# A change to a kernel

A Trainium2 kernel in raw Bass. Each change is traced through the code before it is run; then its result is given, and at the end why.

## The inputs

From the reference program:

~~~python
kernel_name = 'mk_vit_tower_d1_tok_img768_r4_e442e7'
~~~

The reference program's inputs, by name, type and shape:

~~~text
x: float32 [64, 3, 224, 224]
L0_tok_W: float32 [192, 768]
L0_tok_b: float32 [192]
L0_attn_qkv_w: float32 [576, 192]
L0_attn_qkv_b: float32 [576]
L0_attn_ln_g: float32 [192]
L0_attn_ln_b: float32 [192]
L0_ffn_W1: float32 [8, 768, 192]
L0_ffn_b1: float32 [8, 768]
L0_ffn_W2: float32 [8, 192, 768]
L0_ffn_b2: float32 [8, 192]
L0_ffn_Wr1: float32 [192, 192]
L0_ffn_br1: float32 [192]
L0_ffn_Wr2: float32 [8, 192]
L0_ffn_br2: float32 [8]
~~~

## The kernel

This version passes the check below. Parts that the changes do not touch are left out, as marked.

~~~python
from contextlib import ExitStack
import concourse.bass as bass
from concourse import mybir
F32 = mybir.dt.float32
F16 = mybir.dt.float16
BF16 = mybir.dt.bfloat16
U32 = mybir.dt.uint32
ALU = mybir.AluOpType
ACT = mybir.ActivationFunctionType
AX = mybir.AxisListType
P = 128
IMAGES = 64
TOKENS = 196
DIM = 192
HI = DIM - P
PATCH_DIM = 768
PCH = PATCH_DIM // P
HEADS = 12
HEAD_DIM = 16
HG = 4
GROUPS = HEADS // HG
ROWS = 2 * HEAD_DIM
HALF = TOKENS // 2
PAIR = 2
PAIRS = IMAGES // PAIR
COLS = PAIR * TOKENS
TILES = PAIR * 2
STEPS = GROUPS * PAIR
ALL_STEPS = PAIRS * STEPS
BETA = 0.2
EPS = 1e-5
SCALE = HEAD_DIM ** -0.5
PW = TOKENS + 2
BODY_PAIRS = 2
BODY_STEPS = BODY_PAIRS * STEPS
BODIES = PAIRS // BODY_PAIRS
EXPERTS = 8
HIDDEN = 768
FCH = HIDDEN // P
UNITS = FCH // 2
GT = 256
GTILES = GT // P
FGROUPS = IMAGES * TOKENS // GT
EU = EXPERTS * UNITS
LAG = 2
MID = 4
def wait(eng, sem, value):
    if not isinstance(value, int) or value > 0:
        eng.wait_ge(sem, value)
class Step:
    def __init__(self, body, kk, ahead):
        k = kk + ahead
        self.s = body * BODY_STEPS + k
        self.pair = body * BODY_PAIRS + k // STEPS
        self.there = not isinstance(body, int) or 0 <= self.s < ALL_STEPS
        self.q = (k // STEPS) % 2
        self.odd = k % 2
        self.group = k % GROUPS
        self.image = (k // GROUPS) % PAIR
        self.first = k % STEPS == 0
        self.before = body + (k // STEPS) // 2
class Pair:
    def __init__(self, body, kk, ahead):
        k = kk // STEPS + ahead
        self.u = body * BODY_PAIRS + k
        self.there = not isinstance(body, int) or 0 <= self.u < PAIRS
        self.q = k % 2
        self.before = body + k // 2
def run_bodies(eng, step):
    step(0, -1)
    for kk in range(BODY_STEPS):
        step(0, kk)
    with eng.Fori(1, BODIES - 1) as body:
        for kk in range(BODY_STEPS):
            step(body, kk)
    for kk in range(BODY_STEPS + 2):
        step(BODIES - 1, kk)
def attention_phase(nc, x_t, w_tok, w_qk_a, w_qk_b, w_v_a, w_v_b, b_tok, b_qk, b_v, ln_cols, row_consts, ident_in,
                    h_dram, att_dram):
    ctx = ExitStack()
    with ctx:
        def sb(name, shape, dt=F32):
            return ctx.enter_context(nc.sbuf_tensor(name, shape, dt))
        def ps(name, shape, dt=F32):
# ... lines 85 to 87 left out
        wtok = sb("wtok", [P, PCH, DIM])
        wqk_a = sb("wqk_a", [P, 2 * GROUPS, P])
        wqk_b = sb("wqk_b", [HI, 2 * GROUPS, P])
        wv_a = sb("wv_a", [P, DIM])
        wv_b = sb("wv_b", [HI, DIM])
        btok = sb("btok", [HALF, DIM])
        bqk = sb("bqk", [P, 2 * GROUPS])
        bq_scaled = sb("bq_scaled", [P, GROUPS])
        bv = sb("bv", [HALF, DIM])
        lnc = sb("lnc", [P, 4])
        rowc = sb("rowc", [P, 2 + HG])
        ident = sb("ident", [P, P])
# ... lines 100 to 105 left out
        x_buf = [sb(f"x_buf{i}", [P, PCH, COLS]) for i in range(2)]
# ... lines 107 to 111 left out
        xn = sb("xn", [HALF, TILES, DIM])
        xt_a = sb("xt_a", [P, COLS])
        xt_b = sb("xt_b", [HI, COLS])
        padded = sb("padded", [P, 2 * GROUPS * PAIR, PW])
# ... lines 116 to 133 left out
        p_bank = [ps(f"p_bank{i}", [P, 512]) for i in range(2)]
# ... lines 135 to 138 left out
        x_in = [sem(f"x_in{i}") for i in range(2)]
        p_ready = [sem(f"p_ready{i}") for i in range(2)]
# ... lines 141 to 146 left out
        xn_ready = sem("xn_ready")
        xt_a_ready = sem("xt_a_ready")
        xt_b_ready = sem("xt_b_ready")
        v_ready = sem("v_ready")
        padded_ready = sem("padded_ready")
        beside_ready = sem("beside_ready")
        qk_ready = sem("qk_ready")
# ... lines 154 to 162 left out
        max_rows_ready = sem("max_rows_ready")
        t_ready = sem("t_ready")
        probs_ready = sem("probs_ready")
        o_ready = sem("o_ready")
# ... lines 167 to 171 left out
        LOADS = [(wtok, w_tok), (wqk_a, w_qk_a), (wqk_b, w_qk_b), (wv_a, w_v_a), (wv_b, w_v_b), (btok, b_tok),
                 (bqk, b_qk), (bv, b_v), (lnc, ln_cols), (rowc, row_consts), (ident, ident_in)]
        STACKED = 16 * 4 * HG
        USES = 6
        CONSTS = 10 + HG + 2
        block = ctx.enter_context(nc.Block())
        @block.sync
        def _(sp):
            for dst, src in LOADS:
                sp.dma_start(dst[:], src).then_inc(weights_in, 16)
            def load_x(pr):
                if pr.there:
                    wait(sp, p_ready[1], USES * (pr.u - 2) + 1)
                    sp.dma_start(x_buf[pr.q][:], x_t[bass.ds(pr.u, 1)].rearrange("o p c n -> (o p) c n")
# ... lines 186 to 191 stand in the diff
                    order = ((qk_hi, qk_lo, qk_hi, qk_lo), (qk_hi, qk_hi, qk_lo, qk_lo))[which]
                    for r, part in enumerate(order):
                        for hh in range(HG):
                            sp.dma_start(dst[32 * r:32 * r + 32, hh::HG, :],
                                         part[32 * hh:32 * hh + 32, tiles, :].rearrange("p (g i) n -> p g (i n)",
                                                                                      i=PAIR)
                                         ).then_inc((q_stacked, k_stacked)[which], 16)
            def rows(dram, pr):
                return dram[bass.ds(pr.u, 1)].rearrange("o c p e -> p (o c) e")
            def store_h(pr):
                if pr.there:
                    sp.wait_ge(h_ready, 2 * pr.u + 2)
                    sp.dma_start(rows(h_dram, pr), h_buf[:]).then_inc(h_stored, 16)
            def store_att(pr):
                if pr.there:
                    sp.wait_ge(att_ready, (pr.u + 1) * STEPS)
                    sp.dma_start(rows(att_dram, pr), att[pr.q][:]).then_inc(att_stored[pr.q], 16)
            def step(body, kk):
                k = kk % STEPS
                if kk == -1:
                    load_x(Pair(0, 0, 0))
                    load_x(Pair(0, 0, 1))
                    store_h(Pair(0, 0, 0))
# ... lines 215 to 228 stand in the diff
            for i in range(2):
                sp.wait_ge(att_stored[i], 16 * PAIRS // 2)
        @block.tensor
# ... lines 232 to 285 stand in the diff
                    pe.wait_ge(max_rows_ready, min(st.s + 3, ALL_STEPS) if isinstance(st.s, int) else st.s + 3)
                    wait(pe, att_ready, st.s)
                    for u in range(2):
                        last = nc.tensor.transpose(m_bank[0:HALF, u * P:(u + 1) * P],
                                                   mixed[st.odd][:, u * HALF:(u + 1) * HALF], ident[:])
                    last.then_inc(back_ready, 1)
# ... lines 292 to 303 stand in the diff
                            last = nc.tensor.matmul(s_bank[hh % 2][0:HALF, u, 0:TOKENS],
# ... lines 305 to 314 stand in the diff
                            out = t_bank[hh % 2][0:HALF, v, 0:TOKENS]
                            nc.tensor.matmul(out, k_stack[st.q][:, head, head_cols(st, v)],
                                             q_stack[st.q][:, head, head_cols(st)], start=True, stop=False)
                            last = nc.tensor.matmul(out, max_sel[:, hh, :],
                                                    max_rows[st.odd][:].rearrange("p u n -> p (u n)"),
                                                    start=False, stop=True)
                        last.then_inc(t_ready, 1)
            def mix(st):
                if st.there:
                    pe.wait_ge(probs_ready, HG * (st.s + 1))
                    if st.first:
                        pe.wait_ge(v_ready, PAIR * (st.pair + 1))
                    wait(pe, mixed_ready, st.s)
                    for v in range(2):
                        for hh in range(HG):
                            last = nc.tensor.matmul(o_bank[32 * hh:32 * hh + 32, 0:TOKENS],
                                                    v_buf[st.q][:, 2 * st.image + v, HG * st.group + hh, :],
                                                    probs[st.odd][:, hh, v, :], start=(v == 0), stop=(v == 1))
                    last.then_inc(o_ready, 1)
            def transpose_max(st):
                if st.there:
                    pe.wait_ge(max_parts_ready, st.s + 1)
                    wait(pe, att_ready, st.s - 2)
                    for u in range(2):
# ... lines 339 to 369 stand in the diff
            for i in range(2):
                nc.vector.memset(v_buf[i][:], 0.0).then_inc(consts_set, 1)
                nc.vector.memset(max_parts[i][:], 0.0).then_inc(consts_set, 1)
            nc.vector.memset(padded[:], 0.0).then_inc(consts_set, 1)
# ... lines 374 to 379 left out
            dve.wait_ge(weights_in, 16 * len(LOADS))
            for hh in range(HG):
                nc.vector.tensor_copy(max_sel[:, hh, :], rowc[:, 2 + hh:3 + hh].to_broadcast([P, HALF])
                                      ).then_inc(consts_set, 1)
# ... lines 384 to 395 stand in the diff
                    nc.vector.tensor_copy(parts[:, :, :, 0], row_max[st.odd][:]).then_inc(max_hi_ready, 1)
                    dve.wait_ge(max_hi_ready, st.s + 1)
                    nc.vector.tensor_tensor(parts[:, :, :, 1], row_max[st.odd][:], parts[:, :, :, 0], ALU.subtract
                                            ).then_inc(max_parts_ready, 1)
            def normalise(st):
                if st.there:
                    dve.wait_ge(back_ready, st.s + 1)
                    wait(dve, att_ready, st.s)
                    if st.first:
                        wait(dve, att_stored[st.q], 16 * st.before)
                    nc.vector.reciprocal(recip[:], back_tr[:, :, :, HEAD_DIM:HEAD_DIM + 1]).then_inc(recip_ready, 1)
                    dve.wait_ge(recip_ready, st.s + 1)
                    width = HG * HEAD_DIM
                    out = att[st.q][:, 2 * st.image:2 * st.image + 2, st.group * width:(st.group + 1) * width]
                    nc.vector.tensor_tensor(out.rearrange("p u (h d) -> p u h d", h=HG),
# ... lines 411 to 413 left out
            def take_h(pr, half):
                if pr.there:
                    dve.wait_ge(p_ready[half], USES * pr.u + 1)
                    if half == 0:
                        wait(dve, h_stored, 16 * pr.u)
                        wait(dve, xn_ready, pr.u)
                    h2 = h_buf[:, 2 * half:2 * half + 2, :]
                    nc.vector.tensor_tensor(h2, p_bank[half][0:HALF, 0:2 * DIM].rearrange("p (c e) -> p c e", c=2),
                                            btok[:].unsqueeze(1).to_broadcast([HALF, 2, DIM]), ALU.add
                                            ).then_inc(h_ready, 1)
                    dve.wait_ge(h_ready, 2 * pr.u + half + 1)
                    for c in (2 * half, 2 * half + 1):
                        nc.vector.bn_stats(stats[:, c, :], h_buf[:, c, :]).then_inc(stats_ready, 1)
                    if half == 1:
                        dve.wait_ge(stats_ready, TILES * (pr.u + 1))
                        wait(dve, rstd_ready, pr.u)
                        nc.vector.memset(spacer[:], 0.0)
                        for c in range(TILES):
                            nc.vector.bn_aggr(meanvar[:, c, :], stats[:, c, :]).then_inc(meanvar_ready, 1)
            def layernorm(pr):
                if pr.there:
                    dve.wait_ge(rstd_ready, pr.u + 1)
                    wait(dve, xt_b_ready, pr.u)
                    for c in range(TILES):
                        ins = nc.vector.tensor_scalar(xn[:, c, :], h_buf[:, c, :], meanvar[:, c, 0:1], rstd[:, c:c + 1],
                                                      ALU.subtract, ALU.mult)
                    ins.then_inc(xn_ready, 1)
            def take_xt_a(pr):
                if pr.there:
                    dve.wait_ge(p_ready[0], USES * pr.u + 2)
                    nc.vector.tensor_scalar(xt_a[:], p_bank[0][:, 0:COLS], lnc[:, 0:1], lnc[:, 1:2], ALU.mult, ALU.add
                                            ).then_inc(xt_a_ready, 1)
            def take_v(pr):
# ... lines 447 to 453 stand in the diff
                            bv[:].rearrange("p (h d) -> p h d", h=HEADS).unsqueeze(1)
                            .to_broadcast([HALF, 2, HEADS, HEAD_DIM]), ALU.add).then_inc(v_ready, 1)
            def add_tilde(pr, which):
                if pr.there:
                    tiles = slice(which * GROUPS * PAIR, (which + 1) * GROUPS * PAIR)
                    dve.wait_ge(beside_ready, 2 * pr.u + which + 1)
                    wait(dve, lo_ready, 2 * pr.u + which - 1)
# ... lines 461 to 500 stand in the diff
            def copy_mixed(st):
                if st.there:
                    act.wait_ge(o_ready, st.s + 1)
                    wait(act, back_ready, st.s - 1)
                    nc.scalar.copy(mixed[st.odd][:], o_bank[:, 0:TOKENS]).then_inc(mixed_ready, 1)
            def copy_max_rows(st):
                if st.there:
                    act.wait_ge(max_tr_ready, st.s + 1)
                    wait(act, t_ready, HG * (st.s - 1))
                    nc.scalar.copy(max_rows[st.odd][:], max_tr[:, :, 0:HALF]).then_inc(max_rows_ready, 1)
            def take_xt_b(pr):
                if pr.there:
# ... lines 513 to 557 stand in the diff
            pool.wait_ge(consts_set, CONSTS)
            def inverse_deviation(pr):
                if pr.there:
                    pool.wait_ge(meanvar_ready, TILES * (pr.u + 1))
# ... lines 562 to 567 left out
                    wait(pool, xn_ready, pr.u)
                    nc.gpsimd.tensor_tensor(rstd[:], var_eps[1][:], minus_half[:], ALU.pow).then_inc(rstd_ready, 1)
            def add_beside(pr, which):
                if pr.there:
                    tiles = slice(which * GROUPS * PAIR, (which + 1) * GROUPS * PAIR)
                    pool.wait_ge(padded_ready, 2 * GROUPS * pr.u + GROUPS * (which + 1))
                    wait(pool, qk_ready, 2 * pr.u + which - 1)
                    nc.gpsimd.tensor_tensor(beside[:, tiles, :], padded[:, tiles, 0:TOKENS], padded[:, tiles, 2:PW],
                                            ALU.add).then_inc(beside_ready, 1)
            def take_low(pr, which):
                if pr.there:
                    tiles = slice(which * GROUPS * PAIR, (which + 1) * GROUPS * PAIR)
                    pool.wait_ge(hi_ready, 2 * pr.u + which + 1)
                    wait(pool, (q_stacked, k_stacked)[which], STACKED * pr.u)
                    nc.gpsimd.tensor_tensor(qk_lo[:, tiles, :], qk[:, tiles, :], qk_hi[:, tiles, :], ALU.subtract
                                            ).then_inc(lo_ready, 1)
            def step(body, kk):
                k = kk % STEPS
                if kk == -1:
                    first = Pair(0, 0, 0)
                    inverse_deviation(first)
                    add_beside(first, 0)
                    add_beside(first, 1)
# ... lines 591 to 602 stand in the diff
                 ident_in, b1_parts, out):
    ctx = ExitStack()
    with ctx:
        def sb(name, shape, dt=F32):
# ... lines 607 to 614 left out
        w1l_b = sb("w1l_b", [HI + 3, EXPERTS, HIDDEN], BF16)
        w2h = sb("w2h", [P, EXPERTS, FCH, DIM], BF16)
        w2l = sb("w2l", [P, EXPERTS, FCH, DIM], BF16)
# ... lines 618 to 631 left out
        ident = sb("ident2", [P, P])
# ... lines 633 to 642 left out
        xn = sb("xn2", [P, GTILES, 2, P])
# ... lines 644 to 683 left out
        xn_ready = sem("xn_ready2")
# ... lines 685 to 705 left out
        YU = 1 + EXPERTS
# ... lines 707 to 721 left out
        def _(sp):
            sp.dma_start(b1_rows[:], b1).then_inc(b1_in, 16)
            for dst, src in SMALL:
                sp.dma_start(dst[:], src).then_inc(small_in, 16)
            def load_rows(body, q):
                g = 2 * body + q
                if in_range(g):
                    wait(sp, y_ready, g - 1)
                    sp.dma_start(h_in[q][:], rows(h_dram, g)).then_inc(rows_in[q], 16)
                    sp.dma_start(a_in[q][:], rows(att_dram, g)).then_inc(rows_in[q], 16)
            def load_expert(e):
                if e >= 2:
                    sp.wait_ge(w_lo_ready, 3 * (e - 1))
                i = e % 2
                sp.dma_start(stage_a[i][:], w1_a[:, e]).then_inc(stage_in[i], 16)
                sp.dma_start(stage_b[i][:], w1_b[:, e]).then_inc(stage_in[i], 16)
                sp.dma_start(stage_2[i][:], w2[:, e]).then_inc(stage_in[i], 16)
            load_expert(0)
            load_expert(1)
            sp.wait_ge(b1_parts_ready, 5)
            sp.dma_start(b1_parts.rearrange("r (c f) -> c r f", f=P), b1_split[:]).then_inc(b1_parts_stored, 16)
            sp.wait_ge(b1_parts_stored, 16)
            sp.dma_start(w1l_b[HI:HI + 3].rearrange("r e f -> r (e f)"), b1_parts).then_inc(bias_in, 16)
# ... lines 745 to 748 left out
            def group(body, q):
# ... lines 750 to 752 left out
                sp.wait_ge(ye_taken, YU * (g + 1))
                sp.dma_start(rows(out, g), acc[q][:]).then_inc(out_stored[q], 16)
            run_groups(sp, group)
            sp.wait_ge(out_stored[0], 16 * ((FGROUPS + 1) // 2))
            sp.wait_ge(out_stored[1], 16 * (FGROUPS // 2))
        @block.tensor
        def _(pe):
            pe.wait_ge(small_in, 16 * len(SMALL))
            pe.wait_ge(bias_in, 16)
            def transpose_x(body, q):
                g = 2 * body + q
                if in_range(g):
                    pe.wait_ge(xn_ready, g + 1)
                    wait(pe, routed, ROUTE_OPS * (g - 1) + 1)
                    for b in range(2):
                        for j in range(GTILES):
                            last = nc.tensor.transpose(x_bank[:, b, j * P:(j + 1) * P], xn[:, j, b, :], ident[:])
                    last.then_inc(xt_ps_ready, 1)
            def router_hidden(body, q):
                g = 2 * body + q
                if in_range(g):
                    pe.wait_ge(xt_ready, g + 1)
                    wait(pe, gate_t_ready, g)
                    for b, (f0, nf) in enumerate(((0, P), (P, HI))):
                        nc.tensor.matmul(r_bank[0:nf, b, :], r1_a[:, f0:f0 + nf], xt[:, 0, :], start=True, stop=False)
                        last = nc.tensor.matmul(r_bank[0:nf, b, :], r1_b[:, f0:f0 + nf], xt[0:HI, 1, :], start=False,
                                                stop=True)
                    last.then_inc(r1_ready, 1)
            def router_scores(body, q):
                g = 2 * body + q
                if in_range(g):
                    pe.wait_ge(rh_ready, 2 * (g + 1))
                    pe.wait_ge(xh_ready, 3 * (g + 1))
                    for j in range(GTILES):
# ... lines 787 to 789 left out
                        last = nc.tensor.matmul(x_bank[:, 0, j * 8:(j + 1) * 8], rh[0:HI, 1, cols], r2_b[:],
                                                start=False, stop=True)
                    last.then_inc(score_ps_ready, 1)
            def transpose_gates(body, q):
                g = 2 * body + q
                if in_range(g):
                    pe.wait_ge(gate_ready, g + 1)
                    for j in range(GTILES):
                        last = nc.tensor.transpose(r_bank[0:EXPERTS, 0, j * P:(j + 1) * P], gate[q][:, j, :], ident[:])
                    last.then_inc(gate_ps_ready, 1)
            def gated_bias(g, q):
                pe.wait_ge(gate_t_ready, g + 1)
                use, bank = YU * g, y_bank[q * YU % 2]
                wait(pe, ye_taken, use - 1)
                for j in range(GTILES):
                    last = nc.tensor.matmul(bank[:, j, 0:DIM], gate_t[:, j * P:(j + 1) * P], b2_sb[:], start=True,
                                            stop=True)
                last.then_inc(ye_ready, 1)
            def hidden(g, q, n):
# ... lines 809 to 816 left out
                for c in range(2):
# ... lines 818 to 823 left out
                    last = nc.tensor.matmul(o, w1l_b[:, e, f], xe[q][:], start=False, stop=True)
                last.then_inc(mid_ready, 1)
            def project(g, q, n):
                e, c0 = n // UNITS, 2 * (n % UNITS)
                use, bank = YU * g + 1 + e, y_bank[(q * YU + 1 + e) % 2]
# ... lines 829 to 831 left out
                for j in range(GTILES):
                    cols = slice(j * P, (j + 1) * P)
                    for c in range(2):
                        first = n % UNITS == 0 and c == 0 and j == 0
# ... lines 836 to 841 left out
                        last = nc.tensor.matmul(o, ml[n % MID][:, c, cols], w2h[:, e, c0 + c, :], start=False,
                                                stop=end, skip_group_check=True)
                last.then_inc(mixed_in, 1)
# ... lines 845 to 871 left out
        def _(dve):
            def b1_split_op(ins, n):
                ins.then_inc(b1_parts_ready, 1)
# ... lines 875 to 903 left out
            def layernorm(body, q):
                g = 2 * body + q
                if in_range(g):
                    dve.wait_ge(rstd_ready, g + 1)
                    wait(dve, xt_ps_ready, g)
                    for j in range(GTILES):
                        for b, f0, c0, nf in ((0, 0, 0, P), (1, P, 0, HI), (1, P, HI, HI)):
                            last = nc.vector.tensor_scalar(xn[:, j, b, c0:c0 + nf], y_buf[q][:, j, f0:f0 + nf],
                                                           meanvar[:, j, 0:1], rstd[:, j:j + 1],
                                                           ALU.subtract, ALU.mult)
                    last.then_inc(xn_ready, 1)
# ... lines 915 to 968 left out
            def take_expert(g, q, e):
                dve.wait_ge(ye_ready, YU * g + 2 + e)
                dve.wait_ge(ye_taken, YU * g + 1 + e)
                for j in range(GTILES):
                    last = nc.vector.scalar_tensor_tensor(acc[q][:, j, :], y_bank[(q * YU + 1 + e) % 2][:, j, 0:DIM],
                                                          gate[q][:, j, e:e + 1], acc[q][:, j, :], ALU.mult, ALU.add)
                last.then_inc(ye_taken, 1)
            def take_low(g, n):
                dve.wait_ge(mh_ready, EU * g + n + 1)
                wait(dve, mixed_in, EU * g + n - MID + 1)
                nc.vector.scalar_tensor_tensor(ml[n % MID][:], mid_bank[n % MID][:], 0.0, mh[n % MID][:],
                                               ALU.max, ALU.subtract).then_inc(ml_ready, 1)
# ... lines 981 to 1010 left out
        def _(act):
# ... lines 1012 to 1037 left out
            def exponentials(body, q):
                g = 2 * body + q
                if in_range(g):
                    act.wait_ge(routed, ROUTE_OPS * g + 5)
                    nc.scalar.activation(expd[:], less_top[:], ACT.Exp).then_inc(expd_ready, 1)
# ... lines 1043 to 1048 left out
            def take_high(g, n):
                act.wait_ge(mid_ready, EU * g + n + 1)
                wait(act, mixed_in, EU * g + n - MID + 1)
                nc.scalar.activation(mh[n % MID][:], mid_bank[n % MID][:], ACT.Relu).then_inc(mh_ready, 1)
# ... lines 1053 to 1123 left out
    for hh in range(HG):
# ... lines 1125 to 1160 left out
~~~

## The check

Each version is built for the chip and then run in the instruction-level simulator with its race detector on. The run must end, and the outputs must be finite and agree with the reference within bounds. A version can fail by a data race, a semaphore race, a deadlock, NaN or inf, wrong values, a read of memory that it has not written, or a refusal by the build. The simulator fills memory that was never written with NaN and refuses most reads of bytes that still belong to an earlier tile.

## Change 1, to the kernel above

~~~diff
--- before.py
+++ after.py
@@ -186,6 +186,7 @@
                                  ).then_inc(x_in[pr.q], 16)
             def stack(pr, which):
                 if pr.there:
+                    wait(sp, t_ready, HG * STEPS * (pr.u - 1))
                     sp.wait_ge(lo_ready, 2 * pr.u + which + 1)
                     dst = (q_stack, k_stack)[which][pr.q]
                     tiles = slice(which * GROUPS * PAIR, (which + 1) * GROUPS * PAIR)
@@ -215,14 +216,14 @@
                     stack(Pair(0, 0, 0), 0)
                     stack(Pair(0, 0, 0), 1)
                     store_h(Pair(0, 0, 1))
+                elif k == 0:
+                    load_x(Pair(body, kk, 2))
                 elif k == 1:
-                    load_x(Pair(body, kk, 2))
+                    stack(Pair(body, kk, 1), 0)
+                    stack(Pair(body, kk, 1), 1)
+                elif k == 2:
                     store_att(Pair(body, kk, -1))
-                elif k == 2:
-                    stack(Pair(body, kk, 1), 0)
-                elif k == 3:
-                    stack(Pair(body, kk, 1), 1)
-                elif k == 5:
+                elif k == 4:
                     store_h(Pair(body, kk, 2))
             run_bodies(sp, step)
             sp.wait_ge(h_stored, 16 * PAIRS)
@@ -232,54 +233,52 @@
         def _(pe):
             pe.wait_ge(weights_in, 16 * len(LOADS))
             pe.wait_ge(consts_set, CONSTS)
-            def project_patches(pr, half):
-                if pr.there:
-                    if half == 0:
-                        pe.wait_ge(x_in[pr.q], 16 * (pr.before + 1))
-                    wait(pe, padded_ready, USES * (pr.u - 1) + 5 + half)
-                    for c in range(2):
-                        t0 = (2 * half + c) * HALF
-                        for f in range(PCH):
-                            last = nc.tensor.matmul(p_bank[half][0:HALF, c * DIM:(c + 1) * DIM],
-                                                    x_buf[pr.q][:, f, t0:t0 + HALF], wtok[:, f, :],
-                                                    start=(f == 0), stop=(f == PCH - 1))
-                    last.then_inc(p_ready[half], 1)
+            def project_patches(pr, half, c):
+                if pr.there:
+                    if c == 0:
+                        if half == 0:
+                            pe.wait_ge(x_in[pr.q], 16 * (pr.before + 1))
+                        wait(pe, v_ready, PAIR * (pr.u - 1) + half + 1)
+                    t0 = (2 * half + c) * HALF
+                    for f in range(PCH):
+                        ins = nc.tensor.matmul(p_bank[half][0:HALF, c * DIM:(c + 1) * DIM],
+                                               x_buf[pr.q][:, f, t0:t0 + HALF], wtok[:, f, :],
+                                               start=(f == 0), stop=(f == PCH - 1))
+                    if c == 1:
+                        ins.then_inc(p_ready[half], 1)
             def claim(pr, n):
                 if 2 <= n < 4:
                     pe.wait_ge((xt_a_ready, xt_b_ready)[n - 2], pr.u + 1)
-                elif 4 <= n < 6:
-                    pe.wait_ge(v_ready, PAIR * pr.u + n - 3)
-                elif n >= 6:
-                    pe.wait_ge(padded_ready, USES * pr.u + n - 5)
+                elif n >= 4:
+                    pe.wait_ge(padded_ready, 2 * GROUPS * pr.u + n - 3)
                 return p_bank[n % 2], p_ready[n % 2]
-            def transpose_xn(pr):
-                if pr.there:
-                    pe.wait_ge(xn_ready, pr.u + 1)
-                    for n, (f0, nf) in enumerate(((0, P), (P, HI))):
-                        bank, ready = claim(pr, n)
-                        for c in range(TILES):
-                            last = nc.tensor.transpose(bank[0:nf, c * HALF:(c + 1) * HALF], xn[:, c, f0:f0 + nf],
-                                                       ident[0:HALF, 0:HALF])
-                        last.then_inc(ready, 1)
-            def project_v(pr):
-                if pr.there:
-                    pe.wait_ge(xt_a_ready, pr.u + 1)
-                    pe.wait_ge(xt_b_ready, pr.u + 1)
-                    for im in range(PAIR):
-                        bank, ready = claim(pr, 2 + im)
-                        for c in range(2):
-                            t0 = (2 * im + c) * HALF
-                            out = bank[0:HALF, c * DIM:(c + 1) * DIM]
-                            nc.tensor.matmul(out, xt_a[:, t0:t0 + HALF], wv_a[:], start=True, stop=False)
-                            last = nc.tensor.matmul(out, xt_b[:, t0:t0 + HALF], wv_b[:], start=False, stop=True)
-                        last.then_inc(ready, 1)
-            def project_qk(pr, which):
-                if pr.there:
-                    for i in range(which * GROUPS, (which + 1) * GROUPS):
-                        bank, ready = claim(pr, 4 + i)
-                        nc.tensor.matmul(bank[:, 0:COLS], wqk_a[:, i, :], xt_a[:], start=True, stop=False)
-                        nc.tensor.matmul(bank[:, 0:COLS], wqk_b[:, i, :], xt_b[:], start=False, stop=True
-                                         ).then_inc(ready, 1)
+            def transpose_xn(pr, n):
+                if pr.there:
+                    if n == 0:
+                        pe.wait_ge(xn_ready, pr.u + 1)
+                    f0, nf = ((0, P), (P, HI))[n]
+                    bank, ready = claim(pr, n)
+                    for c in range(TILES):
+                        last = nc.tensor.transpose(bank[0:nf, c * HALF:(c + 1) * HALF], xn[:, c, f0:f0 + nf],
+                                                   ident[0:HALF, 0:HALF])
+                    last.then_inc(ready, 1)
+            def project_qk(pr, i):
+                if pr.there:
+                    if i == 0:
+                        pe.wait_ge(xt_b_ready, pr.u + 1)
+                    bank, ready = claim(pr, 2 + i)
+                    nc.tensor.matmul(bank[:, 0:COLS], wqk_a[:, i, :], xt_a[:], start=True, stop=False)
+                    nc.tensor.matmul(bank[:, 0:COLS], wqk_b[:, i, :], xt_b[:], start=False, stop=True
+                                     ).then_inc(ready, 1)
+            def project_v(pr, im):
+                if pr.there:
+                    bank, ready = claim(pr, 2 + 2 * GROUPS + im)
+                    for c in range(2):
+                        t0 = (2 * im + c) * HALF
+                        out = bank[0:HALF, c * DIM:(c + 1) * DIM]
+                        nc.tensor.matmul(out, xt_a[:, t0:t0 + HALF], wv_a[:], start=True, stop=False)
+                        last = nc.tensor.matmul(out, xt_b[:, t0:t0 + HALF], wv_b[:], start=False, stop=True)
+                    last.then_inc(ready, 1)
             def transpose_back(st):
                 if st.there:
                     pe.wait_ge(mixed_ready, st.s + 1)
@@ -292,12 +291,12 @@
             def head_cols(st, u=None):
                 t0 = st.image * TOKENS + (0 if u is None else u * HALF)
                 return slice(t0, t0 + (TOKENS if u is None else HALF))
-            def scores(st):
+            def scores(st, heads):
                 if st.there:
-                    if st.first:
+                    if st.first and heads[0] == 0:
                         pe.wait_ge(q_stacked, (st.pair + 1) * STACKED)
                         pe.wait_ge(k_stacked, (st.pair + 1) * STACKED)
-                    for hh in range(HG):
+                    for hh in heads:
                         head = HG * st.group + hh
                         wait(pe, max_ready, HG * st.s + hh - 1)
                         for u in range(2):
@@ -305,10 +304,11 @@
                                                     q_stack[st.q][:, head, head_cols(st, u)],
                                                     k_stack[st.q][:, head, head_cols(st)], start=True, stop=True)
                         last.then_inc(s_ready, 1)
-            def scores_less_max(st):
+            def scores_less_max(st, heads):
                 if st.there:
-                    pe.wait_ge(max_rows_ready, st.s + 1)
-                    for hh in range(HG):
+                    if heads[0] == 0:
+                        pe.wait_ge(max_rows_ready, st.s + 1)
+                    for hh in heads:
                         head = HG * st.group + hh
                         wait(pe, probs_ready, HG * st.s + hh - 1)
                         for v in range(2):
@@ -339,31 +339,62 @@
                         last = nc.tensor.transpose(max_tr[:, u, 0:HALF], max_parts[st.odd][:, u, :],
                                                    ident16[0:HALF, 0:HALF])
                     last.then_inc(max_tr_ready, 1)
+            def before_max(body, kk):
+                k = kk % STEPS
+                if k == 0:
+                    project_qk(Pair(body, kk, 1), 3)
+                    project_qk(Pair(body, kk, 1), 4)
+                elif k == 1:
+                    project_v(Pair(body, kk, 1), 0)
+                elif k == 2:
+                    project_patches(Pair(body, kk, 2), 0, 1)
+                elif k == 3:
+                    project_patches(Pair(body, kk, 2), 1, 1)
+                elif k == 4:
+                    transpose_xn(Pair(body, kk, 2), 0)
+                elif k == 5:
+                    project_qk(Pair(body, kk, 2), 0)
+            def after_max(body, kk):
+                k = kk % STEPS
+                if k == 0:
+                    project_qk(Pair(body, kk, 1), 5)
+                elif k == 1:
+                    project_v(Pair(body, kk, 1), 1)
+                    project_patches(Pair(body, kk, 2), 0, 0)
+                elif k == 2:
+                    project_patches(Pair(body, kk, 2), 1, 0)
+                elif k == 4:
+                    transpose_xn(Pair(body, kk, 2), 1)
+                elif k == 5:
+                    project_qk(Pair(body, kk, 2), 1)
+                    project_qk(Pair(body, kk, 2), 2)
+            def fill_pipeline():
+                for u in range(2):
+                    pr = Pair(0, 0, u)
+                    for half in range(2):
+                        for c in range(2):
+                            project_patches(pr, half, c)
+                    transpose_xn(pr, 0)
+                    transpose_xn(pr, 1)
+                    for i in range((2 - u) * GROUPS):
+                        project_qk(pr, i)
+                    if u == 0:
+                        project_v(pr, 0)
+                        project_v(pr, 1)
             def step(body, kk):
-                k = kk % STEPS
+                if kk == -1:
+                    fill_pipeline()
                 transpose_back(Step(body, kk, -2))
-                if kk == -1:
-                    first = Pair(0, 0, 0)
-                    project_patches(first, 0)
-                    project_patches(first, 1)
-                    transpose_xn(first)
-                    project_v(first)
-                    project_qk(first, 0)
-                    project_qk(first, 1)
-                    project_patches(Pair(0, 0, 1), 0)
-                    project_patches(Pair(0, 0, 1), 1)
-                scores(Step(body, kk, 1))
-                scores_less_max(Step(body, kk, 0))
+                scores(Step(body, kk, 1), (0, 1))
+                scores_less_max(Step(body, kk, 0), (0, 1))
                 mix(Step(body, kk, -1))
+                scores(Step(body, kk, 1), (2, 3))
+                scores_less_max(Step(body, kk, 0), (2, 3))
                 if kk >= 0:
-                    if k == 0:
-                        transpose_xn(Pair(body, kk, 1))
-                        project_v(Pair(body, kk, 1))
-                    elif k in (1, 2):
-                        project_qk(Pair(body, kk, 1), k - 1)
-                    elif k in (4, 5):
-                        project_patches(Pair(body, kk, 2), k - 4)
+                    before_max(body, kk)
                 transpose_max(Step(body, kk, 1))
+                if kk >= 0:
+                    after_max(body, kk)
             run_bodies(pe, step)
         @block.vector
         def _(dve):
@@ -384,12 +415,14 @@
             nc.vector.tensor_scalar(bq_scaled[:], bqk[:, 0:GROUPS], rowc[:, 0:1], None, ALU.mult
                                     ).then_inc(consts_set, 1)
             nc.vector.tensor_copy(ident16[:], ident[:]).then_inc(consts_set, 1)
-            def row_maxima(st):
+            def row_maxima(st, heads):
                 if st.there:
-                    for hh in range(HG):
+                    for hh in heads:
                         dve.wait_ge(s_ready, HG * st.s + hh + 1)
                         nc.vector.reduce_max(row_max[st.odd][:, :, hh:hh + 1], s_bank[hh % 2][0:HALF, :, 0:TOKENS],
                                              AX.X).then_inc(max_ready, 1)
+            def split_maxima(st):
+                if st.there:
                     dve.wait_ge(max_ready, HG * (st.s + 1))
                     wait(dve, max_tr_ready, st.s - 1)
                     parts = max_parts[st.odd][:].rearrange("p u (h r) -> p u h r", h=HG)
@@ -447,7 +480,7 @@
                 if pr.there:
                     wait(dve, o_ready, STEPS * (pr.u - 1))
                     for im in range(PAIR):
-                        dve.wait_ge(p_ready[im], USES * pr.u + 3)
+                        dve.wait_ge(p_ready[im], USES * pr.u + USES)
                         out = v_buf[pr.q][:, 2 * im:2 * im + 2, :, 0:HEAD_DIM]
                         nc.vector.tensor_tensor(
                             out, p_bank[im][0:HALF, 0:2 * DIM].rearrange("p (c h d) -> p c h d", c=2, h=HEADS),
@@ -461,40 +494,47 @@
                     nc.vector.scalar_tensor_tensor(qk[:, tiles, :], beside[:, tiles, :], rowc[:, 1:2],
                                                    padded[:, tiles, 1:TOKENS + 1], ALU.mult, ALU.add
                                                    ).then_inc(qk_ready, 1)
+            def fill_pipeline():
+                for u in range(2):
+                    pr = Pair(0, 0, u)
+                    take_h(pr, 0)
+                    take_h(pr, 1)
+                    layernorm(pr)
+                    take_xt_a(pr)
+                    if u == 0:
+                        add_tilde(pr, 0)
+                        add_tilde(pr, 1)
+                        take_v(pr)
             def step(body, kk):
                 k = kk % STEPS
                 if kk == -1:
-                    first, second = Pair(0, 0, 0), Pair(0, 0, 1)
-                    take_h(first, 0)
-                    take_h(first, 1)
-                    layernorm(first)
-                    take_xt_a(first)
-                    take_v(first)
-                    add_tilde(first, 0)
-                    add_tilde(first, 1)
-                    take_h(second, 0)
-                    take_h(second, 1)
-                row_maxima(Step(body, kk, 1))
-                if kk >= 0 and k == 0:
-                    layernorm(Pair(body, kk, 1))
+                    fill_pipeline()
+                row_maxima(Step(body, kk, 1), (0, 1))
                 normalise(Step(body, kk, -2))
+                if kk >= 0 and k == 4:
+                    layernorm(Pair(body, kk, 2))
+                row_maxima(Step(body, kk, 1), (2, 3))
+                split_maxima(Step(body, kk, 1))
                 if kk >= 0:
                     if k == 0:
-                        take_xt_a(Pair(body, kk, 1))
+                        add_tilde(Pair(body, kk, 1), 0)
+                    elif k == 1:
                         take_v(Pair(body, kk, 1))
+                        add_tilde(Pair(body, kk, 1), 1)
                     elif k in (2, 3):
-                        add_tilde(Pair(body, kk, 1), k - 2)
-                    elif k in (4, 5):
-                        take_h(Pair(body, kk, 2), k - 4)
+                        take_h(Pair(body, kk, 2), k - 2)
+                    elif k == 4:
+                        take_xt_a(Pair(body, kk, 2))
             run_bodies(dve, step)
         @block.scalar
         def _(act):
             act.wait_ge(weights_in, 16 * len(LOADS))
             act.wait_ge(consts_set, CONSTS)
-            def exponentials(st):
+            def exponentials(st, heads):
                 if st.there:
-                    wait(act, o_ready, st.s - 1)
-                    for hh in range(HG):
+                    if heads[0] == 0:
+                        wait(act, o_ready, st.s - 1)
+                    for hh in heads:
                         act.wait_ge(t_ready, HG * st.s + hh + 1)
                         nc.scalar.activation(probs[st.odd][:, hh], t_bank[hh % 2][0:HALF, :, 0:TOKENS], ACT.Exp
                                              ).then_inc(probs_ready, 1)
@@ -513,45 +553,60 @@
                     act.wait_ge(p_ready[1], USES * pr.u + 2)
                     nc.scalar.activation(xt_b[:], p_bank[1][0:HI, 0:COLS], ACT.Identity, bias=lnc[0:HI, 3:4],
                                          scale=lnc[0:HI, 2:3]).then_inc(xt_b_ready, 1)
-            def take_qk(pr, which):
-                if pr.there:
-                    wait(act, qk_ready, 2 * pr.u + which - 1)
-                    for i in range(which * GROUPS, (which + 1) * GROUPS):
-                        n = 4 + i
-                        act.wait_ge(p_ready[n % 2], USES * pr.u + 2 + n // 2)
-                        out = padded[:, PAIR * i:PAIR * (i + 1), 1:TOKENS + 1]
-                        src = p_bank[n % 2][:, 0:COLS].rearrange("p (i n) -> p i n", i=PAIR)
-                        if which == 0:
-                            ins = nc.scalar.activation(out, src, ACT.Identity, bias=bq_scaled[:, i:i + 1],
-                                                       scale=rowc[:, 0:1])
-                        else:
-                            ins = nc.scalar.activation(out, src, ACT.Identity, bias=bqk[:, i:i + 1])
-                        ins.then_inc(padded_ready, 1)
+            def take_qk(pr, i):
+                if pr.there:
+                    which, n = i // GROUPS, 2 + i
+                    if i % GROUPS == 0:
+                        wait(act, qk_ready, 2 * pr.u + which - 1)
+                    act.wait_ge(p_ready[n % 2], USES * pr.u + 2 + n // 2)
+                    out = padded[:, PAIR * i:PAIR * (i + 1), 1:TOKENS + 1]
+                    src = p_bank[n % 2][:, 0:COLS].rearrange("p (i n) -> p i n", i=PAIR)
+                    if which == 0:
+                        ins = nc.scalar.activation(out, src, ACT.Identity, bias=bq_scaled[:, i:i + 1],
+                                                   scale=rowc[:, 0:1])
+                    else:
+                        ins = nc.scalar.activation(out, src, ACT.Identity, bias=bqk[:, i:i + 1])
+                    ins.then_inc(padded_ready, 1)
             def take_high(pr, which):
                 if pr.there:
                     tiles = slice(which * GROUPS * PAIR, (which + 1) * GROUPS * PAIR)
                     act.wait_ge(qk_ready, 2 * pr.u + which + 1)
                     wait(act, (q_stacked, k_stacked)[which], STACKED * pr.u)
                     nc.scalar.copy(qk_hi[:, tiles, :], qk[:, tiles, :]).then_inc(hi_ready, 1)
+            def fill_pipeline():
+                for u in range(2):
+                    pr = Pair(0, 0, u)
+                    take_xt_b(pr)
+                    for i in range((2 - u) * GROUPS):
+                        take_qk(pr, i)
+                    if u == 0:
+                        take_high(pr, 0)
+                        take_high(pr, 1)
             def step(body, kk):
                 k = kk % STEPS
                 if kk == -1:
-                    first = Pair(0, 0, 0)
-                    take_xt_b(first)
-                    take_qk(first, 0)
-                    take_qk(first, 1)
-                    take_high(first, 0)
-                    take_high(first, 1)
-                exponentials(Step(body, kk, 0))
+                    fill_pipeline()
+                exponentials(Step(body, kk, 0), (0, 1))
                 copy_mixed(Step(body, kk, -1))
+                exponentials(Step(body, kk, 0), (2, 3))
                 if kk >= 0:
                     if k == 0:
-                        take_xt_b(Pair(body, kk, 1))
-                    elif k in (1, 2):
-                        take_qk(Pair(body, kk, 1), k - 1)
+                        take_qk(Pair(body, kk, 1), 3)
+                        take_qk(Pair(body, kk, 1), 4)
+                    elif k == 2:
+                        take_high(Pair(body, kk, 1), 1)
+                    elif k == 5:
+                        take_qk(Pair(body, kk, 2), 0)
                 copy_max_rows(Step(body, kk, 1))
-                if kk >= 0 and k in (2, 3):
-                    take_high(Pair(body, kk, 1), k - 2)
+                if kk >= 0:
+                    if k == 0:
+                        take_qk(Pair(body, kk, 1), 5)
+                        take_high(Pair(body, kk, 1), 0)
+                    elif k == 4:
+                        take_xt_b(Pair(body, kk, 2))
+                    elif k == 5:
+                        take_qk(Pair(body, kk, 2), 1)
+                        take_qk(Pair(body, kk, 2), 2)
             run_bodies(act, step)
         @block.gpsimd
         def _(pool):
@@ -591,12 +646,13 @@
                     take_low(first, 0)
                     take_low(first, 1)
                     inverse_deviation(Pair(0, 0, 1))
-                elif k in (1, 2):
-                    add_beside(Pair(body, kk, 1), k - 1)
+                elif k == 0:
+                    add_beside(Pair(body, kk, 1), 0)
+                    take_low(Pair(body, kk, 1), 0)
+                elif k == 1:
+                    add_beside(Pair(body, kk, 1), 1)
+                    take_low(Pair(body, kk, 1), 1)
                 elif k == 3:
-                    take_low(Pair(body, kk, 1), 0)
-                    take_low(Pair(body, kk, 1), 1)
-                elif k == 5:
                     inverse_deviation(Pair(body, kk, 2))
             run_bodies(pool, step)
 def expert_phase(nc, h_dram, att_dram, w1_a, w1_b, w2, b1, wr1_a, wr1_b, br1, wr2_a, wr2_b, br2, b2, expert_ids,
~~~

### Trace

1. Hunks in diff order.
   - SP `stack` gains `wait(sp, t_ready, HG * STEPS * (pr.u - 1))`.
   - SP `step` moves: `load_x` k=1→0, both `stack` calls k=2,3→1, `store_att` k=1→2, `store_h` k=5→4.
   - PE `project_patches` is split by c, `claim` is renumbered, qk now precedes v, and the helpers are split by index (`p_bank`, `p_ready`, `padded_ready`, `v_ready`).
   - PE `scores` and `scores_less_max` take head lists; `before_max`, `after_max` and `fill_pipeline` set a new order.
   - DVE `row_maxima` is split off from `split_maxima`, `take_v` waits at `USES`, and the step order changes.
   - ACT `exponentials` takes heads, `take_qk` is per i, and there is a fill and a new order.
   - Pool: `add_beside`, `take_low` and `inverse_deviation` move to k=0, 1 and 3.

2. Constants: STEPS = 3*2 = 6, BODY_STEPS = 12, BODIES = 16, PAIRS = 32, STACKED = 256, USES = 6.

3. New wait in `stack`: does it protect q_stack/k_stack[q]? Pair u reuses the buffers of pair u-2. `t_ready` rises 4 per step, 24 per pair, so 24*(u-1) means pairs 0..u-2 have finished `scores_less_max`, the last reader. For u=2 the value is 24. On PE the matching `scores` precede it, and the Trainium skill's tensor engine page states that matmuls complete in program order. Can it block? At k=1 of pair u the argument is u+1, so it asks 24*u, the steps already done by pair u-1. It closes.

4. SP step, the moved calls. `load_x` at k=0 asks `p_ready[1] >= 6u+1` for pair u+2, and pair u's patches were run earlier. `store_h(pair+2)` at k=4 asks `h_ready` from `take_h` at k=2,3, which precedes it.
   `store_att(Pair(body, kk, -1))` now stands under `elif k == 2`. Which trips reach it? Pair.u = 2*body + kk//6 - 1.
   Body 0: kk=2 gives u=-1, not there; kk=8 gives u=0.
   Middle body 7: kk=2 gives 13, kk=8 gives 14.
   Last body 15: `for kk in range(BODY_STEPS + 2): step(BODIES - 1, kk)` runs kk=0..13. kk=2 gives 29 and kk=8 gives 30. u=31 needs kk=14 (14//6=2, 30+2-1=31). kk=12 has k=0 and kk=13 has k=1, so kk=14 is never issued. With the old k==1 the call at kk=13 stored u=31.

5. Is pair 31 stored elsewhere? The only `store_att` call is this one. After the bodies, SP runs `sp.wait_ge(h_stored, 16 * PAIRS)` and then `for i in range(2): sp.wait_ge(att_stored[i], 16 * PAIRS // 2)`, that is 256 each. Even pairs 0..30 are 16 stores, so `att_stored[0]` reaches 256. Odd pairs 1..29 are 15 stores, so `att_stored[1]` stops at 240. `store_att` is the only printed incrementer. SP stays in that wait.

6. Could a stall or a fault come earlier? PE bank sequence per pair: patches use 1, xn use 2, qk i has n=2+i and use 2+n//2, giving 3,3,4,4,5,5; v has n=8,9 and use 6. `take_v` waits `USES * pr.u + USES`, use 6; `take_qk` waits 2 + n//2, matching. `claim` for n=4 asks `padded_ready >= 6u+1`, which is qk 0, the previous tenant of bank 0; n=9 asks 6u+6, which is qk 5 on bank 1. Patches of pair u wait `v_ready >= 2(u-1)+half+1`, the previous tenant. Every claim names the right reader.

7. xt_a and xt_b: could `take_xt_a(u)` overwrite what `project_v(u-1)` still reads? It waits `p_ready[0] >= 6u+2`, raised by `transpose_xn(u,0)`. On PE that follows `project_v(u-1,*)` in the k=1 slot (k=4 against k=1), and in the fill too, so PE completion order closes it. xt_b has the same shape with bank 1.

8. padded, beside, qk: `take_qk(u,0)` asks `qk_ready >= 2u-1`, the tilde (u-1,0) finished; i=3 asks 2u, the tilde (u-1,1). That tilde waits `beside_ready`, so Pool has read padded. `add_tilde(u,0)` asks `lo_ready >= 2u-1`, `take_low(u-1,0)`, which itself waited `hi_ready`. `take_high` and `take_low` wait for stacking of u-1. These close.

9. Prologue: PE issues all of pair 0, then patches of pair 1 wait `v_ready` 1 and 2, which DVE's fill `take_v` raises after the tildes; Pool's `add_beside(first,*)` serves those. `layernorm(1)` needs `rstd_ready` 2 from Pool's `inverse_deviation(1)`, behind `take_low(first,*)`, which ACT's `take_high` precedes. `take_h(1)` asks `h_stored` 16, and SP has issued `store_h(0)`. No cycle shows.

10. Steady order: at k=4 DVE runs `row_maxima (0,1)`, `normalise`, `layernorm`, `row_maxima (2,3)`; PE's `scores (2,3)` waits only on max of heads 0 and 1, and `transpose_xn` comes afterwards. At k=0 ACT takes qk 3 and 4, then `copy_max_rows`, then qk 5 and `take_high 0`; PE issues 3 and 4 before `transpose_max` and 5 after. Pool's k=0 pair needs `hi_ready` from that `take_high`. The orders agree. v_buf: `take_v` asks `o_ready >= 6(u-1)`, covering pair u-2.

11. att reuse: pair 31's first `normalise` asks `att_stored[1] >= 16*15 = 240`, met by pair 29 at kk=2 of body 15. So the engines reach the end of their loops, and only SP's tail count is short.

12. Forecast: no race appears among the printed accesses. The one fault holds on every schedule: the drain of two extra trips no longer reaches the k==2 slot, pair 31's att is never stored, and SP waits for 256 with `att_stored[1]` ending at 240. The run is expected to stop in a hang before any output is compared.

Verdict before the run: it deadlocks (chance of passing: 2 in 100).

### Result

The version deadlocked.

~~~text
DeadlockException: Deadlock detected!
simulate(): machine quiescent with 5 timeline(s) still parked — deadlock:
  The program has branches, so an instruction said to be still to come may never run.
  Core 0: SP is stuck at I-5022 (UnconditionalBranch, just after kernel.py:209): att_stored1 (Sem137) is 240 and must be >= 256. Everything found on this core that adds to it has run; SP I-373 (DMACopy, kernel.py:209) is the last in program order.
  Core 0: PE is stuck at I-5030 (EventSemaphore, just before kernel.py:825): barrier_Pool_Activation_PE_DVE_SP_release (Sem97) is 0 and must be >= 1. PL I-5037 (EventSemaphore, just before kernel.py:1139) would add 4, but comes 1 instruction after I-5036, where PL is stuck; 1 more instruction would add to it.
  Core 0: PL is stuck at I-5036 (EventSemaphore, just after kernel.py:637): barrier_Pool_Activation_PE_DVE_SP_gather (Sem96) is 3 and must be >= 4. SP I-5033 (Drain, just before kernel.py:779) would add 1, but comes 1 instruction after I-5022, where SP is stuck; 4 more instructions would add to it.
  Core 0: ACT is stuck at I-5028 (EventSemaphore, just before kernel.py:1072): barrier_Pool_Activation_PE_DVE_SP_release (Sem97) is 0 and must be >= 1. PL I-5037 (EventSemaphore, just before kernel.py:1139) would add 4, but comes 1 instruction after I-5036, where PL is stuck; 1 more instruction would add to it.
  ... the rest is left out
~~~

## Trying a fix

Steps 4 and 5 found this fault. The message puts SP at `att_stored1` 240 with 256 needed: the short count of the tail wait. PE, PL and ACT are stuck only at the barrier behind SP. The call must occupy a slot that kk=13 reaches.

~~~diff
--- before.py
+++ after.py
@@ -222,5 +222,4 @@
                     stack(Pair(body, kk, 1), 0)
                     stack(Pair(body, kk, 1), 1)
-                elif k == 2:
                     store_att(Pair(body, kk, -1))
                 elif k == 4:
~~~

At kk=13 `store_att` now stores pair 31, so `att_stored[1]` gets its sixteenth increment of 16 and reaches 256. The call follows both `stack` calls and precedes `store_h`, as before, so the order of SP's earlier work is unchanged and only one store is added. Its wait for 192 `att_ready` counts is met by DVE's last trip. What remains is a race or a wrong value that the hang may have hidden; none shows in the printed lines. Chance of passing: 93 in 100.

The patched version passed the check.

The run confirms that pair 31's store ends the hang and that the outputs agree; the patched version was not run on a chip. It cures the fault and gives up only the separate `k == 2` slot: SP's queue keeps its order and gains one store. The cause's "must occupy a slot that kk=13 reaches" is too strong: kk=12 reaches the `k == 0` slot, a third extra trip in `run_bodies` would reach kk=14, and a store of pair 31 between `run_bodies(sp, step)` and the closing waits would also supply the missing count.

## Why change 1 failed

The rule is the code's own arithmetic: a call with pair offset -1 reaches pair 31 in body 15 only at kk = 12 or later, and the drain ends at kk = 13. Its slot must therefore be k = 0 or k = 1, or the drain must be longer, or pair 31 must be stored after the loop. Before the change the slot was k = 1, which the second drain trip reaches. A chip would hang at the same wait, with pair 31's rows of `att_dram` unwritten.

The trace in hindsight. The forecast was right. Steps 4 and 5 decided it and hold. Step 11's claim that the other engines finish fits PE, ACT and Pool parked at the barrier; the DVE line is left out of the message. The closed questions of steps 3 and 6 to 10 were reached by the failing run without an earlier stop, though its outputs were not compared. The patched version passes with the same bank, padded and xt order and with the `t_ready` wait still in `stack`, so no second fault was hidden. Whether that added wait is needed was not tested by either run.

To carry over. When a pipelined loop's call with a negative stage offset moves to a later slot, recompute the last drain index that reaches it, and count the stores against the closing semaphore wait.
